# A change to a kernel

A Trainium2 kernel in raw Bass. Each change is traced through the code before it is run; then its result is given, and at the end why.

## The inputs

The reference program's inputs, by name, type and shape:

~~~text
x: float32 [8, 256, 512]
cond_2048: float32 [8, 512]
L0_cond_W_emb: float32 [512, 1024]
L0_cond_b_emb: float32 [1024]
L0_cond_g_norm: float32 [512]
L0_cond_W_qkv: float32 [512, 1536]
L0_cond_g_q: float32 [32]
L0_cond_g_k: float32 [32]
L0_cond_W_out: float32 [512, 512]
L0_ffn_norm_w: float32 [512]
L0_ffn_gate_w: float32 [32, 512]
L0_ffn_w13: float32 [32, 512, 512]
L0_ffn_w2: float32 [32, 256, 512]
L0_ffn_shared_gate_w: float32 [512, 256]
L0_ffn_shared_up_w: float32 [512, 256]
L0_ffn_shared_down_w: float32 [256, 512]
~~~

## The kernel

This version passes the check below. Parts that the changes do not touch are left out, as marked.

~~~python
from contextlib import ExitStack
import concourse.bass as bass
from concourse import mybir
F32 = mybir.dt.float32
F32R = mybir.dt.float32r
I32 = mybir.dt.int32
U32 = mybir.dt.uint32
ALU = mybir.AluOpType
ACT = mybir.ActivationFunctionType
AX_X = mybir.AxisListType.X
P = 128
NB, SEQ, D = 8, 256, 512
KC = D // P
HEADS, DH = 16, 32
TPB = SEQ // P
NT = NB * TPB
NTOK = NB * SEQ
HPC = P // DH
HPU = 2
UNITS = HEADS // HPU
BLK = HPU * TPB
E, I, TOPK = 32, 256, 4
# ... lines 23 to 29 stand in the diff
OBUF = 4
FIRST, LAST, MID1, MID2 = range(OBUF)
PIECE = D
PIECES = WN // PIECE
PIECES1 = W1N // PIECE
# ... lines 35 to 63 left out
def wait(eng, sem, value):
    if isinstance(value, int) and value <= 0:
        return
    eng.wait_ge(sem, value)
def adaln_moe_kernel(nc, x, cond, W_emb, b_emb, g_norm, W_qkv, g_q, g_k, W_out, norm_w, gate_w, w13, w2,
# ... lines 69 to 75 stand in the diff
    eo_t = eo_d.rearrange("(t p) d -> t p d", p=P)
    with ExitStack() as ctx:
        def sb(name, shape, dt=F32):
            return ctx.enter_context(nc.sbuf_tensor(name, shape, dt))
        def pb(name, shape):
            return ctx.enter_context(nc.psum_tensor(name, shape, F32))
        def sem(name):
            return ctx.enter_context(nc.semaphore(name))
        x_all = sb("x_all", [P, NT, D])
        wbuf = sb("wbuf", [P, WBUF, WN])
# ... lines 86 to 94 left out
        nw = sb("nw", [P, D])
        gate_rows = sb("gate_rows", [E, D])
        gateT = sb("gateT", [P, KC, E])
# ... lines 98 to 104 stand in the diff
        xsq = sb("xsq", [P, D])
        ssx = sb("ssx", [P, 2])
        rsx = sb("rsx", [P, 2])
        sq = sb("sq", [P, D])
# ... lines 109 to 112 left out
        kq_sb = sb("kq_sb", [P, 2, D])
# ... lines 114 to 128 left out
        idxf = sb("idxf", [P, TPB, TOPK])
        wexp = sb("wexp", [P, NT, TOPK])
        wsum = sb("wsum", [P, NT])
        wrec = sb("wrec", [P, NT])
        w_all = sb("w_all", [P, NT, TOPK])
        onehot = sb("onehot", [P, TPB, TOPK, E])
        mask = sb("mask", [P, TPB, E])
        cum = sb("cum", [P, TPB, E])
        posk = sb("posk", [P, TPB, TOPK])
# ... lines 138 to 147 stand in the diff
        idx_cur = sb("idx_cur", [P, CH], I32)
        scat_cur = sb("scat_cur", [P, TPB, TOPK], I32)
        tok_cur = sb("tok_cur", [P, TPB], I32)
        xT_hi = sb("xT_hi", [P, KC, P], F32R)
        xT_lo = sb("xT_lo", [P, KC, P], F32R)
        sg = sb("sg", [P, I])
        hid = sb("hid", [P, I])
        hidT_hi = sb("hidT_hi", [P, IC, P], F32R)
        hidT_lo = sb("hidT_lo", [P, IC, P], F32R)
        rows_c = wbuf[:, :, :].rearrange("p a n -> p (a n)")[:, 0:2 * 4 * D].rearrange("p (a k n) -> p a k n", a=2, k=4)
# ... lines 158 to 160 left out
        with ExitStack() as first_use:
            wqkv = early("wqkv", [P, KC, 3 * D])
            wout = early("wout", [P, KC, D])
            qk_hat = early("qk_hat", [P, 4, D])
            qT = early("qT", [P, TPB, KC, P])
            kT = early("kT", [P, KC, TPB, P])
            xs = early("xs", [P, 2, D])
            xmT = early("xmT", [P, 2, KC, P])
            v_next = early("v_next", [P, TPB, D])
            v_sb = early("v_sb", [P, TPB, D])
        wsplit = sb("wsplit", [P, 2, 2 * WN], F32R)
        xrows = sb("xrows", [P, CH, D])
        orow = sb("orow", [P, OBUF, D])
        rows_s = xrows[:, 0:2, :]
        psS = pb("psS", [P, 2, HPU, TPB, SEQ])
        psP = pb("psP", [P, 2, KC, P])
        psO = pb("psO", [P, D])
        psF = pb("psF", [P, D])
        psG1 = psS[:, 0, 0, :, :].rearrange("p a n -> p (a n)")
        psXT = psS[:, 0, 1, :, :].rearrange("p a (c n) -> p (a c) n", n=P)
        psG2 = psS[:, 1, 0, :, :].rearrange("p a n -> p (a n)")
        psHT = psS[:, 1, 1, 0, :].rearrange("p (c n) -> p c n", n=P)
        x_loaded = sem("x_loaded")
        emb_loaded, wemb_loaded, wqkv_loaded, wout_loaded = (sem(f"{n}_loaded") for n in ("emb", "wemb", "wqkv", "wout"))
        small_loaded, gate_loaded = sem("small_loaded"), sem("gate_loaded")
        zeros_set, ident_raw, consts_ready, table_cleared = sem("zeros_set"), sem("ident_raw"), sem("consts_ready"), sem("table_cleared")
        embT_ps, embT_sb, ss_ps, ss_added, mod_step, mod_ready = (sem(n) for n in ("embT_ps", "embT_sb", "ss_ps", "ss_added", "mod_step", "mod_ready"))
        gateT_ps, gateT_sb, wout_ready, gqk_step, nw_ready = (sem(n) for n in ("gateT_ps", "gateT_sb", "wout_ready", "gqk_step", "nw_ready"))
        xsq_done, rsx_done, xs_ready, xT_ps, xT_sb = (sem(n) for n in ("xsq_done", "rsx_done", "xs_ready", "xT_ps", "xT_sb"))
        kq_ps, kq_sq, kq_ss, kq_rs, kq_hat, v_ps, v_ready = (sem(n) for n in ("kq_ps", "kq_sq", "kq_ss", "kq_rs", "kq_hat", "v_ps", "v_ready"))
        kq_copied, h_copied, v_moved, qk_ps, qk_ready = (sem(n) for n in ("kq_copied", "h_copied", "v_moved", "qk_ps", "qk_ready"))
        scores_ready, max_ready, exp_done, sums_read = (sem(n) for n in ("scores_ready", "max_ready", "exp_done", "sums_read"))
        pT_ps, pT_sb0, pT_sb1, pv_done, probs_ready = (sem(n) for n in ("pT_ps", "pT_sb0", "pT_sb1", "pv_done", "probs_ready"))
        oT_ready, h_ps, hsq_done, rsh_done, xn_ready, h_added = (sem(n) for n in ("oT_ready", "h_ps", "hsq_done", "rsh_done", "xn_ready", "h_added"))
        nT_ps, nT_ready, rt_ps, lg_ready, xn_stored = (sem(n) for n in ("nT_ps", "nT_ready", "rt_ps", "lg_ready", "xn_stored"))
        top_done, rt_step, wexp_in, wexp_done, mask_ready, pos_ps, totals_ps, w_ready = (sem(n) for n in ("top_done", "rt_step", "wexp_in", "wexp_done", "mask_ready", "pos_ps", "totals_ps", "w_ready"))
        scat_ready, meta_ready, scattered, tab_loaded, tabf_ready, tabT_ps, idx_ready = (sem(n) for n in ("scat_ready", "meta_ready", "scattered", "tab_loaded", "tabf_ready", "tabT_ps", "idx_ready"))
        rows_in = [sem(f"rows_in{c}") for c in range(CH)]
        idx_copied, w_loaded = sem("idx_copied"), sem("w_loaded")
        xt_done, xTs_ready, g1_done, sg_ready, hid_ready, ht_done, hidT_ready, g2_done, orow_ready = (
            sem(n) for n in ("xt_done", "xTs_ready", "g1_done", "sg_ready", "hid_ready", "ht_done", "hidT_ready", "g2_done", "orow_ready"))
# ... lines 202 to 208 stand in the diff
        x_eps, h_eps, kq_eps = sem("x_eps"), sem("h_eps"), sem("kq_eps")
        w_hi, w_split, xhi_done, hhi_done = (sem(n) for n in ("w_hi", "w_split", "xhi_done", "hhi_done"))
        ws_loaded, eo_complete, gqk_ready, cum_ready, cum_next, slots_ready, cnt_step, w_step = (
            sem(n) for n in ("ws_loaded", "eo_complete", "gqk_ready", "cum_ready", "cum_next", "slots_ready", "cnt_step", "w_step"))
        block = ctx.enter_context(nc.Block())
        def batches(eng, body):
            body(0, True, False, False)
            with eng.Fori(1, NB - 2) as b:
                body(b, False, False, False)
# ... lines 218 to 227 stand in the diff
            return wbuf[:, f % WBUF, cols], wsplit[:, f % 2, cols], wsplit[:, f % 2, lows]
        HI_PIECES = (range(0, 3), range(3, 4), range(4, PIECES))
        LO_PIECES = (range(0, 2), range(2, 4), range(4, PIECES))
        NO_PIECES = ((), (), ())
# ... lines 232 to 234 left out
        def _(sp):
            sp.dma_start(x_all[:, 0:TPB, :], x_t[0:TPB].rearrange("t p d -> p t d")).then_inc(x_loaded, 16)
# ... lines 237 to 240 left out
            for b in range(1, NB):
                sp.wait_ge(x_loaded, 16 * b)
                sp.dma_start(x_all[:, TPB * b:TPB * (b + 1), :],
                             x_t[TPB * b:TPB * (b + 1)].rearrange("t p d -> p t d")).then_inc(x_loaded, 16)
            def load_expert(e):
                dst = wbuf[:, (e + 1) % WBUF, :]
                sp.dma_start(dst[:, 0:W1N].rearrange("p (k n) -> p k n", k=KC),
                             w13[e].rearrange("(k p) n -> p k n", p=P)).then_inc(w_loaded, 16)
# ... lines 249 to 264 stand in the diff
            with sp.Fori(0, NB) as b:
                for t in range(TPB):
                    sp.wait_ge(xn_ready, TPB * b + t + 1)
                    sp.dma_start(xn_t[TPB * b + t], xn[:, t, :]).then_inc(xn_stored, 16)
                    sp.wait_ge(xn_stored, 16 * (TPB * b + t + 1))
                    sp.sem_inc(xn_free, 1)
            sp.wait_ge(w_split, PIECES)
            sp.wait_ge(w_loaded, 64)
            load_expert(2)
# ... lines 274 to 326 stand in the diff
            def pool_wait(sem, value):
                wait(pool, sem, value)
                if not isinstance(value, int):
                    pool.sem_inc(pool_passed, 1)
            pool.memset(zeros_i[:, :], 0).then_inc(zeros_set, 1)
# ... lines 332 to 338 stand in the diff
            pool_wait(ident_raw, 5)
            pool.affine_select(out=ident[:, :], in_=ident[:, :], compare_op=ALU.not_equal, fill=1.0, base=0,
                               pattern=[[-1, P]], channel_multiplier=1).then_inc(consts_ready, 1)
            pool.affine_select(out=tri[:, :], in_=ones[:, :], compare_op=ALU.is_ge, fill=0.0, base=-1,
                               pattern=[[1, P]], channel_multiplier=-1).then_inc(consts_ready, 1)
# ... lines 344 to 381 left out
            def shared_rows(j):
                for c in range(CH):
                    if not (isinstance(j, int) and j == 0):
                        pool_wait(xt_done, (j - 1) * CH + c + 1)
                    pool.dma_start(xrows[:, c, :], xn_t[j * CH + c]).then_inc(rows_in[c], 16)
# ... lines 387 to 395 left out
            def body(b, first, last, before_last):
# ... lines 397 to 399 left out
                for u in range(UNITS):
# ... lines 401 to 407 left out
                    if last and u == 0:
                        pool_wait(v_ready, NT)
                        pool_wait(xn_stored, 16 * CH)
                        shared_rows(0)
            batches(pool, body)
            for t in range(TPB):
                product_rs("op", NB - 1, t)
            scatter(NB - 1)
# ... lines 416 to 434 stand in the diff
                    pool.indirect_dma_start(
                        out=xrows[:, c, :], out_offset=None, in_=xn_d,
                        in_offset=bass.IndirectOffsetOnAxis(ap=idx_cur[:, c:c + 1], axis=0)).then_inc(rows_in[c], 16)
                rows(0)
                rows(1)
                with pool.If(more_steps > 1):
                    rows(2)
                    with pool.If(more_steps > 2):
# ... lines 443 to 447 left out
            pool_wait(idx_ready, 1)
            pool_wait(meta_ready, 1)
            gather(0)
# ... lines 451 to 456 stand in the diff
                pool.tensor_copy(slot_cur[:, a, :], slot_i[:, tile, :]).then_inc(slot_copied, 1)
                pool_wait(slot_copied, tile + 1)
                for k in range(TOPK):
                    pool.indirect_dma_start(
                        out=rows_c[:, a, k, :], out_offset=None, in_=eo_d,
                        in_offset=bass.IndirectOffsetOnAxis(ap=slot_cur[:, a, k:k + 1], axis=0)).then_inc(rows_c_in[a], 16)
# ... lines 463 to 468 left out
        def _(pe):
# ... lines 470 to 496 left out
            def small(task, b, u, in_loop=True):
# ... lines 498 to 513 left out
                if kind == "pos":
                    wait(pe, cum_ready, b + off + 1)
                    dst = psP[:, bank, 0, 0:TPB * E]
# ... lines 517 to 559 left out
            before = []
            for kind, _, t in BIG[2:]:
                big((kind, 0, t), 0, before)
                before = [copy_of(kind, 0, t)]
# ... lines 564 to 566 left out
            def body(b, first, last, before_last):
                def transposed_probs(u):
# ... lines 569 to 574 left out
                    for kind, bb, t in held:
# ... lines 576 to 578 left out
                        done = {"xT": xT_sb, "nT": nT_ready, "qk": qk_ready, "rt": lg_ready}[kind]
# ... lines 580 to 621 left out
            pe.wait_ge(lg_ready, NT)
            pe.matmul(psP[:, 0, 0, 0:E], ones[:, :], cum[:, TPB - 1, :], start=True, stop=False)
            pe.matmul(psP[:, 0, 0, 0:E], ones[:, :], mask[:, TPB - 1, :], start=False, stop=True).then_inc(totals_ps, 1)
            def split_parts(x_hi, x_lo, base, n):
                for c in range(n):
                    hi, lo = slice(base + c * D, base + (c + 1) * D), slice(WN + base + c * D, WN + base + (c + 1) * D)
# ... lines 628 to 630 left out
            def step_gate_up(k, w):
                wait(pe, xTs_ready, k + 1)
# ... lines 633 to 640 stand in the diff
                    return
                wait(pe, hidT_ready, k + 1)
                wait(pe, orow_ready, k)
                for hT, cols, start, stop in split_parts(hidT_hi, hidT_lo, W1N, IC):
                    mm = pe.matmul(psG2, hT, w[:, cols], start=start, stop=stop)
                mm.then_inc(g2_done, 1)
            def step_hidden(k):
                wait(pe, hid_ready, k + 1)
                transposes(psHT, hid[:, :], k=IC).then_inc(ht_done, 1)
            def rest(k, k_before, rows, w_before, w_wait=None):
                if rows is not None:
                    step_rows(*rows)
                if w_wait is not None:
                    pe.wait_ge(w_split, w_wait)
                step_down(k_before, w_before)
                step_hidden(k)
            def weights(e):
                return wsplit[:, (e + 1) % 2, :], PIECES * (e + 2)
            def first_product(k, e):
# ... lines 660 to 709 stand in the diff
                tile = TPB * b + t
                wait(act, x_loaded, 16 * (b + 1))
                wait(act, rsx_done, tile - 1)
                wait(act, xsq_done, tile)
                act.activation(xsq[:, :], x_all[:, tile, :], ACT.Square, accum_out=ssx[:, t:t + 1]).then_inc(xsq_done, 1)
# ... lines 715 to 796 left out
            def weights_hi(f, i):
                raw, hi, _ = piece_of(f, i)
# ... lines 799 to 804 left out
            def rows_hi(k):
                act.wait_ge(xt_done, k + 1)
                act.activation(xT_hi[:, :, :], psXT, ACT.Copy).then_inc(xhi_done, 1)
            def out_rows(k, buf, stored):
                act.wait_ge(g2_done, k + 1)
                wait(act, orow_stored[buf], 16 * stored)
                act.activation(orow[:, buf, :], psG2, ACT.Copy).then_inc(orow_ready, 1)
            def front(k, more=True, split=None, pieces=()):
                act.wait_ge(g1_done, k + 1)
                act.activation(sg[:, :], psG1[:, 0:I], ACT.Silu).then_inc(sg_ready, 1)
                if more:
                    rows_hi(k + 1)
# ... lines 817 to 878 stand in the diff
                tile = TPB * b + t
                wait(dve, rsx_done, tile + 1)
                wait(dve, xT_ps, tile - 1)
                dve.tensor_scalar(xs[:, t, :], x_all[:, tile, :], rsx[:, t:t + 1], None, ALU.mult).then_inc(xs_ready, 1)
            def product_sums(kind, b, t):
                tile = TPB * b + t
                if kind == "op":
                    wait(dve, h_copied, tile + 1)
                    dve.tensor_tensor(x_all[:, tile, :], h_sb[:, t, :], x_all[:, tile, :], ALU.add).then_inc(h_added, 1)
# ... lines 888 to 950 left out
            def choose(b):
# ... lines 952 to 962 left out
                dve.tensor_tensor(wexp[:, bass.ds(tile0, TPB), :], top8[:, :, 0:TOPK], top8[:, :, 0:1].to_broadcast([P, TPB, TOPK]),
                                  ALU.subtract).then_inc(wexp_in, 1)
                wait(dve, rt_step, steps + 1)
# ... lines 966 to 972 stand in the diff
                dve.reduce_sum(mask[:, :, :], onehot[:, :, :, :].rearrange("p t k e -> p t e k"), AX_X).then_inc(mask_ready, 1)
                wait(dve, mask_ready, b + 1)
                wait(dve, cum_next, b + 1)
                dve.tensor_tensor(cum[:, 1, :], cum[:, 0, :], mask[:, 0, :], ALU.add).then_inc(cum_ready, 1)
            def place(b, bank):
                steps = ROUTE_STEPS * b
                wait(dve, pos_ps, b + 1)
                dve.tensor_tensor(onehot[:, :, :, :], onehot[:, :, :, :],
                                  psP[:, bank, 0, 0:TPB * E].rearrange("p (t e) -> p t e", e=E).unsqueeze(2).to_broadcast([P, TPB, TOPK, E]),
                                  ALU.mult).then_inc(rt_step, 1)
                if not (isinstance(b, int) and b == NB - 1):
                    dve.tensor_tensor(cum[:, 0, :], cum[:, 1, :], mask[:, 1, :], ALU.add).then_inc(cum_next, 1)
# ... lines 985 to 987 left out
                dve.tensor_scalar(over[:, :, :], posk[:, :, :], float(CAP), float(SKIP), ALU.is_ge, ALU.mult).then_inc(rt_step, 1)
                dve.tensor_scalar(posk[:, :, :], posk[:, :, :], float(CAP - 1), None, ALU.min).then_inc(rt_step, 1)
                wait(dve, rt_step, steps + 7)
                dve.scalar_tensor_tensor(out=slot[:, :, :], in0=idxf[:, :, :], scalar=float(CAP), in1=posk[:, :, :],
                                         op0=ALU.mult, op1=ALU.add).then_inc(rt_step, 1)
                wait(dve, rt_step, steps + 8)
# ... lines 994 to 1000 stand in the diff
                    wait(dve, scores_ready, n + 1)
                    wait(dve, exp_done, n - 1)
# ... lines 1003 to 1064 left out
            def hidden(k):
                wait(dve, sg_ready, k + 1)
                dve.tensor_tensor(hid[:, :], psG1[:, I:2 * I], sg[:, :], ALU.mult).then_inc(hid_ready, 1)
            def rows_lo(k):
                dve.wait_ge(xhi_done, k + 1)
                dve.tensor_tensor(xT_lo[:, :, :], psXT, xT_hi[:, :, :], ALU.subtract).then_inc(xTs_ready, 1)
            def front(k, more=True, split=None, pieces=()):
                hidden(k)
                if more:
# ... lines 1074 to 1136 stand in the diff
            dve.wait_ge(w_step, 1)
            dve.reciprocal(wrec[:, :], wsum[:, :]).then_inc(w_step, 1)
# ... lines 1139 to 1169 stand in the diff
def kernel(**inputs):
    import numpy as np
    from concourse import bacc
# ... lines 1173 to 1179 left out
    out = nc.dram_tensor("out_rows", (NB, SEQ, D), F32, kind="ExternalOutput").ap()
# ... lines 1181 to 1183 left out
~~~

## The check

Each version is built for the chip and then run in the instruction-level simulator with its race detector on. The run must end, and the outputs must be finite and agree with the reference within bounds. A version can fail by a data race, a semaphore race, a deadlock, NaN or inf, wrong values, a read of memory that it has not written, or a refusal by the build. The simulator fills memory that was never written with NaN and refuses most reads of bytes that still belong to an earlier tile.

## Change 1, to the kernel above

~~~diff
--- before.py
+++ after.py
@@ -23,7 +23,8 @@
 IC = I // P
 CAP = 2 * NTOK * TOPK // E
 CH = CAP // P
-SH = NTOK // CAP
+SF = 2
+SR = NT - SF * CH
 W1N, W2N = KC * 2 * I, IC * D
 WN = W1N + W2N
 WBUF = 3
@@ -69,7 +70,7 @@
                      w_gate, w_up, w_down, out):
     xn_d = nc.dram_tensor("xn_scratch", [NTOK, D], F32).ap()
     tab_d = nc.dram_tensor("slot_table", [E * CAP, 1], I32).ap()
-    eo_d = nc.dram_tensor("expert_rows", [NTOK + E * CAP, D], F32).ap()
+    eo_d = nc.dram_tensor("expert_rows", [E * CAP, D], F32).ap()
     x_t = x.rearrange("b (t p) d -> (b t) p d", p=P)
     out_t = out.rearrange("b (t p) d -> (b t) p d", p=P)
     xn_t = xn_d.rearrange("(t p) d -> t p d", p=P)
@@ -98,7 +99,7 @@
         ident = sb("ident", [P, P])
         tri = sb("tri", [P, P])
         ones = sb("ones", [P, P])
-        iota_e = sb("iota_e", [P, E])
+        iota_e = sb("iota_e", [P, E + 1])
         tok_id = sb("tok_id", [P, NT], I32)
         zeros_f = sb("zeros_f", [P, 2, D])
         zeros_i = sb("zeros_i", [P, P], I32)
@@ -138,10 +139,10 @@
         over = sb("over", [P, TPB, TOPK])
         slot = sb("slot", [P, TPB, TOPK])
         slot_i = sb("slot_i", [P, NT, TOPK], I32)
-        cnt = sb("cnt", [1, 3, 2, E])
-        cnt_sum = sb("cnt_sum", [1, 2, E])
-        meta_f = sb("meta_f", [1, E, 4])
-        meta = sb("meta", [1, E, 4], I32)
+        cnt = sb("cnt", [1, 3, 2, E + 1])
+        cnt_sum = sb("cnt_sum", [1, E + 1])
+        meta_f = sb("meta_f", [1, E + 1, 4])
+        meta = sb("meta", [1, E + 1, 4], I32)
         tab_i = sb("tab_i", [P, P], I32)
         tab_f = sb("tab_f", [P, P])
         idx_all = sb("idx_all", [P, P], I32)
@@ -202,7 +203,7 @@
         orow_stored = [sem(f"orow_stored{i}") for i in range(OBUF)]
         slot_copied, acc_step, acc_done = sem("slot_copied"), sem("acc_step"), sem("acc_done")
         rows_c_in = [sem(f"rows_c_in{a}") for a in range(2)]
-        rows_s_in = [sem(f"rows_s_in{a}") for a in range(2)]
+        rows_rear = [sem(f"rows_rear{c}") for c in range(CH)]
         out_stored = sem("out_stored")
         eo_zeroed, pool_passed, xn_free = sem("eo_zeroed"), sem("pool_passed"), sem("xn_free")
         dve_passed = sem("dve_passed")
@@ -218,10 +219,10 @@
             body(NB - 2, False, False, True)
             body(NB - 1, False, True, False)
         def steps_of(eng, e):
-            before = eng.value_load(meta[0:1, e, 0:1], min_val=SH * CH - 1, max_val=(SH + E) * CH)
-            return before, before + 1, eng.value_load(meta[0:1, e, 1:2], min_val=1, max_val=CH - 1)
-        def loads_of(eng, e, c):
-            return eng.value_load(meta[0:1, e, c:c + 1], min_val=SH - 1, max_val=SH + E)
+            before = eng.value_load(meta[0:1, e, 0:1], min_val=SF * CH - 1, max_val=(SF + E) * CH)
+            return before, before + 1, eng.value_load(meta[0:1, e, 1:2], min_val=0, max_val=CH - 1)
+        def extra_before(eng, e, c):
+            return eng.value_load(meta[0:1, e, c:c + 1], min_val=0, max_val=E)
         def piece_of(f, i):
             cols = slice(i * PIECE, (i + 1) * PIECE)
             lows = slice(WN + i * PIECE, WN + (i + 1) * PIECE)
@@ -249,16 +250,18 @@
                 sp.dma_start(dst[:, W1N:WN].rearrange("p (k n) -> p k n", k=IC),
                              w2[e].rearrange("(k p) n -> p k n", p=P)).then_inc(w_loaded, 16)
             sp.wait_ge(ss_ps, 1)
-            w1_shared = wbuf[:, 0, 0:W1N].rearrange("p (k n) -> p k n", k=KC)
-            sp.dma_start(w1_shared[:, :, 0:I], w_gate.rearrange("(k p) n -> p k n", p=P)).then_inc(ws_loaded, 16)
-            sp.dma_start(w1_shared[:, :, I:2 * I], w_up.rearrange("(k p) n -> p k n", p=P)).then_inc(ws_loaded, 16)
-            sp.dma_start(wbuf[:, 0, W1N:WN].rearrange("p (k n) -> p k n", k=IC),
-                         w_down.rearrange("(k p) n -> p k n", p=P)).then_inc(ws_loaded, 16)
+            def load_shared():
+                w1_shared = wbuf[:, 0, 0:W1N].rearrange("p (k n) -> p k n", k=KC)
+                sp.dma_start(w1_shared[:, :, 0:I], w_gate.rearrange("(k p) n -> p k n", p=P)).then_inc(ws_loaded, 16)
+                sp.dma_start(w1_shared[:, :, I:2 * I], w_up.rearrange("(k p) n -> p k n", p=P)).then_inc(ws_loaded, 16)
+                sp.dma_start(wbuf[:, 0, W1N:WN].rearrange("p (k n) -> p k n", k=IC),
+                             w_down.rearrange("(k p) n -> p k n", p=P)).then_inc(ws_loaded, 16)
+            load_shared()
             load_expert(0)
             sp.wait_ge(w_loaded, 32)
             load_expert(1)
             sp.wait_ge(zeros_set, 2)
-            eo_cap = eo_d[NTOK:NTOK + E * CAP, :].rearrange("(e c p) d -> e p c d", c=CH, p=P)
+            eo_cap = eo_d.rearrange("(e c p) d -> e p c d", c=CH, p=P)
             with sp.Fori(0, E) as e:
                 sp.dma_start(eo_cap[e, :, 2:CH, :], zeros_f[:, :, :]).then_inc(eo_zeroed, 16)
             sp.wait_ge(eo_zeroed, 16 * E)
@@ -274,53 +277,48 @@
             def store(step, row_tile, buf):
                 sp.wait_ge(orow_ready, step + 1)
                 sp.dma_start(eo_t[row_tile], orow[:, buf, :]).then_inc(orow_stored[buf], 16)
-            def shared(j):
-                for c, buf in enumerate((FIRST, MID1, MID2, LAST)):
-                    store(j * CH + c, j * CH + c, buf)
             def expert(e, fetch):
-                j = SH + e
                 before, s, more_steps = steps_of(sp, e)
                 if fetch:
                     sp.wait_ge(w_split, PIECES * (e + 2))
                     sp.wait_ge(w_loaded, 32 * (e + 3))
                     load_expert(e + WBUF)
-                store(s, j * CH, FIRST)
+                store(s, e * CH, FIRST)
                 with sp.If(more_steps > 1):
-                    store(s + 1, j * CH + 1, MID1)
+                    store(s + 1, e * CH + 1, MID1)
                     with sp.If(more_steps > 2):
-                        store(s + 2, j * CH + 2, MID2)
+                        store(s + 2, e * CH + 2, MID2)
                     with sp.Else():
                         pass
                 with sp.Else():
                     pass
-                store(s + more_steps, j * CH + more_steps, LAST)
-            shared(0)
-            with sp.Fori(1, SH) as j:
-                shared(j)
+                return s + more_steps, e * CH + more_steps
             sp.wait_ge(meta_ready, 1)
             with sp.Fori(0, E - WBUF) as e:
-                expert(e, True)
-            for e in range(E - WBUF, E):
-                expert(e, False)
+                store(*expert(e, True), LAST)
+            sp.wait_ge(w_split, PIECES * (E - WBUF + 2))
+            load_shared()
+            for e in range(E - WBUF, E - 1):
+                store(*expert(e, False), LAST)
+            last_of_all = expert(E - 1, False)
+            before_rear = sp.value_load(meta[0:1, E, 0:1], min_val=SF * CH - 1, max_val=(SF + E) * CH)
+            stored_mids = [extra_before(sp, E, c) for c in (2, 3)]
+            def load_rows(i):
+                sp.wait_ge(xt_done, before_rear + 1 + max(0, i - CH + 1))
+                sp.dma_start(xrows[:, i % CH, :], xn_t[SF * CH + i]).then_inc(rows_rear[i % CH], 16)
+            for i in range(CH):
+                load_rows(i)
+            store(*last_of_all, LAST)
             for buf in (FIRST, LAST):
-                sp.wait_ge(orow_stored[buf], 16 * (SH + E))
-            mids = [loads_of(sp, E - 1, c) + 1 for c in (2, 3)]
-            for buf, count in zip((MID1, MID2), mids):
+                sp.wait_ge(orow_stored[buf], 16 * E)
+            for buf, count in zip((MID1, MID2), stored_mids):
                 sp.wait_ge(orow_stored[buf], 16 * count)
                 sp.sem_inc(eo_complete, 1)
-            def load_shared(tile, a):
-                sp.dma_start(rows_s[:, a, :], eo_t[tile]).then_inc(rows_s_in[a], 16)
-            for a in range(2):
-                load_shared(a, a)
-            def finish(i, more):
-                for a in range(2):
-                    sp.wait_ge(acc_done, 2 * i + a + 1)
-                    sp.dma_start(out_t[2 * i + a], x_all[:, 2 * i + a, :]).then_inc(out_stored, 16)
-                    if more:
-                        load_shared(2 * i + 2 + a, a)
-            with sp.Fori(0, NT // 2 - 1) as i:
-                finish(i, True)
-            finish(NT // 2 - 1, False)
+            for i in range(CH, SR):
+                load_rows(i)
+            with sp.Fori(0, NT) as tile:
+                sp.wait_ge(acc_done, tile + 1)
+                sp.dma_start(out_t[tile], x_all[:, tile, :]).then_inc(out_stored, 16)
             sp.wait_ge(out_stored, 16 * NT)
         @block.gpsimd
         def _(pool):
@@ -332,7 +330,7 @@
             pool.memset(zeros_f[:, :, :], 0.0).then_inc(zeros_set, 1)
             pool.memset(ident[:, :], 0.0).then_inc(ident_raw, 1)
             pool.memset(ones[:, :], 1.0).then_inc(ident_raw, 1)
-            pool.iota(iota_e[:, :], [[1, E]], base=0, channel_multiplier=0,
+            pool.iota(iota_e[:, :], [[1, E + 1]], base=0, channel_multiplier=0,
                       allow_small_or_imprecise_dtypes=True).then_inc(ident_raw, 1)
             pool.iota(tok_id[:, :], [[P, NT]], base=0, channel_multiplier=1).then_inc(ident_raw, 1)
             pool.memset(minus_half[:, :], -0.5).then_inc(ident_raw, 1)
@@ -416,19 +414,17 @@
             shared_rows(1)
             pool_wait(scattered, 16 * NT * TOPK)
             pool.dma_start(tab_i[:, :], tab_d.rearrange("(p n) a -> p (n a)", p=P)).then_inc(tab_loaded, 16)
-            for j in range(2, SH):
-                shared_rows(j)
             def gather(e):
                 for c in range(CH):
-                    loads = SH + e if c < 2 or isinstance(e, int) else loads_of(pool, e - 1, c) + 1
+                    loads = e + SF if c < 2 else extra_before(pool, e, c) + SF
                     pool_wait(rows_in[c], 16 * loads)
                 pool.tensor_copy(idx_cur[:, :], idx_all[:, bass.ds(e * CH, CH)]).then_inc(idx_copied, 1)
                 pool_wait(idx_copied, e + 1)
                 if isinstance(e, int) and e == 0:
-                    prev = (SH - 1) * CH - 1
+                    prev = (SF - 1) * CH - 1
                 else:
-                    prev = pool.value_load(meta[0:1, e - 1, 0:1], min_val=SH * CH - 1, max_val=(SH + E) * CH)
-                before = pool.value_load(meta[0:1, e, 0:1], min_val=SH * CH - 1, max_val=(SH + E) * CH)
+                    prev = pool.value_load(meta[0:1, e - 1, 0:1], min_val=SF * CH - 1, max_val=(SF + E) * CH)
+                before = pool.value_load(meta[0:1, e, 0:1], min_val=SF * CH - 1, max_val=(SF + E) * CH)
                 more_steps = pool.value_load(meta[0:1, e, 1:2], min_val=1, max_val=CH - 1)
                 def rows(c):
                     pool_wait(xt_done, (prev + c + 2) if c < 2 else before + 1)
@@ -451,6 +447,7 @@
             with pool.Fori(1, E) as e:
                 gather(e)
             pool_wait(eo_complete, 2)
+            pool_wait(w_split, PIECES * (E + 2))
             def gather_slots(i, a, tile):
                 if i is not None:
                     pool_wait(acc_done, 2 * i + a + 1)
@@ -633,8 +630,8 @@
                 for xT, cols, start, stop in split_parts(xT_hi, xT_lo, 0, KC):
                     mm = pe.matmul(psG1, xT, w[:, cols], start=start, stop=stop)
                 mm.then_inc(g1_done, 1)
-            def step_rows(c, count):
-                wait(pe, rows_in[c], 16 * count)
+            def step_rows(c, count, loaded=rows_in):
+                wait(pe, loaded[c], 16 * count)
                 transposes(psXT, xrows[:, c, :]).then_inc(xt_done, 1)
             def step_down(k, w):
                 if isinstance(k, int) and k < 0:
@@ -660,50 +657,52 @@
                 w, split = weights(e)
                 pe.wait_ge(w_split, split - PIECES + PIECES1)
                 step_gate_up(k, w)
-            def shared(j_before, last):
+            def shared(k, nxt, w_before=None):
                 w = wsplit[:, 0, :]
-                j = j_before + 1
-                for c in range(CH):
-                    k = j_before * CH + (CH + c)
-                    step_gate_up(k, w)
-                    nxt = (c + 1, j + 1) if c < CH - 1 else (None if last else (0, j + 2))
-                    rest(k, j_before * CH + (CH + c - 1), nxt, w)
+                step_gate_up(k, w)
+                rest(k, k - 1, nxt, w)
             def expert(e, last):
                 before, s, more_steps = steps_of(pe, e)
                 w, split = weights(e)
                 w_before = wsplit[:, e % 2, :]
-                rest(s, before, (1, SH + e + 1), w_before)
+                rest(s, before, (1, e + (SF + 1)), w_before)
                 step_gate_up(s + 1, w)
                 with pe.If(more_steps > 1):
-                    rest(s + 1, s, (2, loads_of(pe, e, 2) + 1), w, split)
+                    rest(s + 1, s, (2, extra_before(pe, e, 2) + (SF + 1)), w, split)
                     step_gate_up(s + 2, w)
                     with pe.If(more_steps > 2):
-                        rest(s + 2, s + 1, (3, loads_of(pe, e, 3) + 1), w)
+                        rest(s + 2, s + 1, (3, extra_before(pe, e, 3) + (SF + 1)), w)
                         step_gate_up(s + 3, w)
                     with pe.Else():
                         pass
                 with pe.Else():
                     pass
                 k = s + more_steps
-                rest(k, before + more_steps, None if last else (0, SH + e + 2), w, split)
-                if last:
-                    step_down(k, w)
-                else:
-                    first_product(k + 1, e + 1)
+                rest(k, before + more_steps, (0, 1, rows_rear) if last else (0, e + (SF + 2)), w, split)
+                first_product(k + 1, e + 1)
+            def rear():
+                before, k, _ = steps_of(pe, E)
+                w, split = weights(E)
+                for i in range(SR):
+                    nxt = ((i + 1) % CH, (i + 1) // CH + 1, rows_rear) if i + 1 < SR else None
+                    rest(k + i, before + i, nxt, w if i else wsplit[:, E % 2, :], None if i == 0 else split)
+                    if i + 1 < SR:
+                        step_gate_up(k + i + 1, w)
+                step_down(k + (SR - 1), w)
             step_rows(0, 1)
             pe.wait_ge(w_split, PIECES)
-            shared(-1, False)
-            with pe.Fori(0, SH - 2) as j_before:
-                shared(j_before, False)
-            shared(SH - 2, True)
+            for k in range(SF * CH):
+                c, j = (k + 1) % CH, (k + 1) // CH
+                shared(k, (c, j + 1) if k + 1 < SF * CH else None)
             pe.wait_ge(tabf_ready, 1)
             pe.transpose(psP[:, 0, 0, :], tab_f[:, :], ident[:, :]).then_inc(tabT_ps, 1)
             pe.wait_ge(meta_ready, 1)
-            step_rows(0, SH + 1)
-            first_product(SH * CH, 0)
+            step_rows(0, SF + 1)
+            first_product(SF * CH, 0)
             with pe.Fori(0, E - 1) as e:
                 expert(e, False)
             expert(E - 1, True)
+            rear()
         @block.scalar
         def _(act):
             def input_square(b, t):
@@ -817,62 +816,68 @@
                 for i in pieces:
                     weights_hi(split, i)
             def back(k, k_before, buf, stored, split=None, pieces=()):
-                if buf is not None:
+                if buf is None:
+                    if not (isinstance(k, int) and k == 0):
+                        act.wait_ge(g2_done, k)
+                else:
                     out_rows(k_before, buf, stored)
                 act.wait_ge(ht_done, k + 1)
                 act.activation(hidT_hi[:, :, :], psHT, ACT.Copy).then_inc(hhi_done, 1)
                 for i in pieces:
                     weights_hi(split, i)
-            def expert(e, last):
+            def expert(e, first, last):
                 before, s, more_steps = steps_of(act, e)
-                pieces, f = (NO_PIECES, None) if last else (HI_PIECES, e + 2)
-                if not last:
+                f = e + 2
+                if last:
+                    act.wait_ge(ws_loaded, 96)
+                else:
                     act.wait_ge(w_loaded, 32 * f)
-                back(s, before, LAST, e + (SH - 1), f, pieces[0])
+                if first:
+                    back(s, before, None, 0, f, HI_PIECES[0])
+                else:
+                    back(s, before, LAST, e - 1, f, HI_PIECES[0])
                 with act.If(more_steps > 1):
-                    front(s + 1, True, f, pieces[1])
-                    back(s + 1, s, FIRST, SH + e, f, pieces[2])
-                    mid1 = loads_of(act, e, 2)
+                    front(s + 1, True, f, HI_PIECES[1])
+                    back(s + 1, s, FIRST, e, f, HI_PIECES[2])
+                    mid1 = extra_before(act, e, 2)
                     with act.If(more_steps > 2):
-                        mid2 = loads_of(act, e, 3)
+                        mid2 = extra_before(act, e, 3)
                         front(s + 2)
                         back(s + 2, s + 1, MID1, mid1)
-                        front(s + 3, not last)
+                        front(s + 3)
                         back(s + 3, s + 2, MID2, mid2)
                     with act.Else():
-                        front(s + 2, not last)
+                        front(s + 2)
                         back(s + 2, s + 1, MID1, mid1)
                 with act.Else():
-                    front(s + 1, not last, f, pieces[1])
-                    back(s + 1, s, FIRST, SH + e, f, pieces[2])
-                if last:
-                    out_rows(s + more_steps, LAST, SH + e)
-                else:
-                    front(s + more_steps + 1)
-            def shared(j_before, first_expert):
-                if first_expert:
-                    act.wait_ge(w_loaded, 32)
-                for c, buf in enumerate((LAST, FIRST, MID1, MID2)):
-                    k = j_before * CH + (CH + c)
-                    pieces = HI_PIECES if first_expert else NO_PIECES
-                    front(k, not (first_expert and c == CH - 1), 1, pieces[1] if c == 1 else ())
-                    if isinstance(k, int) and k == 0:
-                        buf = None
-                    back(k, j_before * CH + (CH + c - 1), buf, j_before + 1 if c else j_before, 1,
-                         pieces[2 * c] if c < 2 else ())
+                    front(s + 1, True, f, HI_PIECES[1])
+                    back(s + 1, s, FIRST, e, f, HI_PIECES[2])
+                front(s + more_steps + 1)
+            def shared(k, pieces_front=(), pieces_back=()):
+                front(k, k + 1 < SF * CH, 1, pieces_front)
+                back(k, k - 1, None, 0, 1, pieces_back)
+            def rear():
+                before, k, _ = steps_of(act, E)
+                for i in range(SR):
+                    back(k + i, before + i, None if i else LAST, E - 1)
+                    if i + 1 < SR:
+                        front(k + i + 1, i + 2 < SR)
             rows_hi(0)
-            shared(-1, False)
+            for k in range((SF - 1) * CH):
+                shared(k)
             act.wait_ge(wexp_in, NB)
             act.activation(wexp[:, :, :], wexp[:, :, :], ACT.Exp).then_inc(wexp_done, 1)
-            with act.Fori(0, SH - 2) as j_before:
-                shared(j_before, False)
-            shared(SH - 2, True)
-            rows_hi(SH * CH)
+            act.wait_ge(w_loaded, 32)
+            for c in range(CH):
+                shared((SF - 1) * CH + c, HI_PIECES[1] if c == 1 else (), HI_PIECES[2 * c] if c < 2 else ())
+            rows_hi(SF * CH)
             act.wait_ge(meta_ready, 1)
-            front(SH * CH)
-            with act.Fori(0, E - 1) as e:
-                expert(e, False)
-            expert(E - 1, True)
+            front(SF * CH)
+            expert(0, True, False)
+            with act.Fori(1, E - 1) as e:
+                expert(e, False, False)
+            expert(E - 1, False, True)
+            rear()
         @block.vector
         def _(dve):
             def input_scale(b, t):
@@ -966,7 +971,7 @@
                 dve.tensor_copy(idxf[:, :, :], idx8[:, :, 0:TOPK]).then_inc(rt_step, 1)
                 wait(dve, rt_step, steps + 2)
                 dve.tensor_tensor(onehot[:, :, :, :].rearrange("p t k e -> p (t k) e"),
-                                  iota_e[:, :].unsqueeze(1).to_broadcast([P, TPB * TOPK, E]),
+                                  iota_e[:, 0:E].unsqueeze(1).to_broadcast([P, TPB * TOPK, E]),
                                   idxf[:, :, :].rearrange("p t k -> p (t k)").unsqueeze(2).to_broadcast([P, TPB * TOPK, E]),
                                   ALU.is_equal).then_inc(rt_step, 1)
                 wait(dve, rt_step, steps + 3)
@@ -994,7 +999,7 @@
                 wait(dve, scattered, 16 * TPB * TOPK * b)
                 dve.tensor_tensor(scat_cur[:, :, :], slot[:, :, :], over[:, :, :], ALU.add).then_inc(scat_ready, 1)
                 dve.tensor_copy(tok_cur[:, :], tok_id[:, bass.ds(TPB * b, TPB)]).then_inc(scat_ready, 1)
-                dve.tensor_scalar(slot_i[:, bass.ds(TPB * b, TPB), :], slot[:, :, :], float(NTOK), None, ALU.add).then_inc(slots_ready, 1)
+                dve.tensor_copy(slot_i[:, bass.ds(TPB * b, TPB), :], slot[:, :, :]).then_inc(slots_ready, 1)
             def body(b, first, last, before_last):
                 def row_max(u):
                     n = UNITS * b + u
@@ -1074,63 +1079,85 @@
                     rows_lo(k + 1)
                 for i in pieces:
                     weights_lo(split, i)
-            def back(k, split=None, pieces=()):
+            def add_shared(k, tile):
+                dve.wait_ge(g2_done, k + 1)
+                dve.wait_ge(h_added, tile + 1)
+                dve.tensor_tensor(x_all[:, tile, :], psG2, x_all[:, tile, :], ALU.add).then_inc(orow_ready, 1)
+            def back(k, split=None, pieces=(), add=None):
+                if add is not None:
+                    add_shared(*add)
                 dve.wait_ge(hhi_done, k + 1)
                 dve.tensor_tensor(hidT_lo[:, :, :], psHT, hidT_hi[:, :, :], ALU.subtract).then_inc(hidT_ready, 1)
                 for i in pieces:
                     weights_lo(split, i)
-            rows_lo(0)
-            def expert(e, last):
+            def shared(k, pieces_front=(), pieces_back=()):
+                front(k, k + 1 < SF * CH, 1, pieces_front)
+                back(k, 1, pieces_back, (k - 1, k - 1) if k else None)
+            def expert(e, first):
                 before, s, more_steps = steps_of(dve, e)
-                pieces, f = (NO_PIECES, None) if last else (LO_PIECES, e + 2)
-                back(s, f, pieces[0])
+                f = e + 2
+                back(s, f, LO_PIECES[0], (SF * CH - 1, SF * CH - 1) if first else None)
                 with dve.If(more_steps > 1):
-                    front(s + 1, True, f, pieces[1])
-                    back(s + 1, f, pieces[2])
+                    front(s + 1, True, f, LO_PIECES[1])
+                    back(s + 1, f, LO_PIECES[2])
                     with dve.If(more_steps > 2):
                         front(s + 2)
                         back(s + 2)
                     with dve.Else():
                         pass
-                    front(s + more_steps, not last)
+                    front(s + more_steps)
                     back(s + more_steps)
                 with dve.Else():
-                    front(s + 1, not last, f, pieces[1])
-                    back(s + 1, f, pieces[2])
-                if not last:
-                    front(s + more_steps + 1)
-            def shared(j, first_expert):
-                for c in range(CH):
-                    pieces = LO_PIECES if first_expert else NO_PIECES
-                    front(j * CH + c, not (first_expert and c == CH - 1), 1, pieces[1] if c == 1 else ())
-                    back(j * CH + c, 1, pieces[2 * c] if c < 2 else ())
-            shared(0, False)
+                    front(s + 1, True, f, LO_PIECES[1])
+                    back(s + 1, f, LO_PIECES[2])
+                front(s + more_steps + 1)
+            def combine(tile, a, loads):
+                dve.wait_ge(rows_c_in[a], 16 * TOPK * loads)
+                for k in range(TOPK):
+                    if k:
+                        wait(dve, acc_step, (TOPK - 1) * tile + k)
+                    add = dve.scalar_tensor_tensor(out=x_all[:, tile, :], in0=rows_c[:, a, k, :], scalar=w_all[:, tile, k:k + 1],
+                                                   in1=x_all[:, tile, :], op0=ALU.mult, op1=ALU.add)
+                    add.then_inc(acc_step if k < TOPK - 1 else acc_done, 1)
+            def rear():
+                before, k, _ = steps_of(dve, E)
+                for i in range(SR):
+                    back(k + i, add=(before + i, SF * CH + i - 1) if i else None)
+                    if i + 1 < SR:
+                        front(k + i + 1, i + 2 < SR)
+                    combine(i, i % 2, i // 2 + 1)
+                add_shared(before + SR, NT - 1)
+                dve.wait_ge(orow_ready, k + SR)
+            rows_lo(0)
+            for k in range((SF - 1) * CH):
+                shared(k)
             dve.wait_ge(totals_ps, 1)
             total = psP[0:1, 0, 0, 0:E]
-            dve.tensor_scalar(cnt[:, 0, 0, :], total, float(2 * P), None, ALU.is_gt).then_inc(cnt_step, 1)
-            dve.tensor_scalar(cnt[:, 0, 1, :], total, float(3 * P), None, ALU.is_gt).then_inc(cnt_step, 1)
-            dve.wait_ge(cnt_step, 2)
-            dve.tensor_tensor(cnt_sum[:, 0, :], cnt[:, 0, 0, :], cnt[:, 0, 1, :], ALU.add).then_inc(cnt_step, 1)
-            src, dst, spare, done = cnt[:, 0, :, :], cnt[:, 1, :, :], cnt[:, 2, :, :], 3
+            dve.memset(cnt[:, 0, :, 0:1], 0.0).then_inc(cnt_step, 1)
+            dve.memset(meta_f[:, E, 1:2], 0.0).then_inc(cnt_step, 1)
+            dve.tensor_scalar(cnt[:, 0, 0, 1:E + 1], total, float(2 * P), None, ALU.is_gt).then_inc(cnt_step, 1)
+            dve.tensor_scalar(cnt[:, 0, 1, 1:E + 1], total, float(3 * P), None, ALU.is_gt).then_inc(cnt_step, 1)
+            dve.wait_ge(cnt_step, 4)
+            dve.scalar_tensor_tensor(out=meta_f[:, 0:E, 1], in0=cnt[:, 0, 0, 1:E + 1], scalar=1.0, in1=cnt[:, 0, 1, 1:E + 1],
+                                     op0=ALU.add, op1=ALU.add).then_inc(cnt_step, 1)
+            src, dst, spare, done = cnt[:, 0, :, :], cnt[:, 1, :, :], cnt[:, 2, :, :], 5
             sh = 1
-            while sh < E:
+            while sh < E + 1:
                 dve.wait_ge(cnt_step, done)
                 dve.tensor_copy(dst[:, :, 0:sh], src[:, :, 0:sh]).then_inc(cnt_step, 1)
-                dve.tensor_tensor(dst[:, :, sh:E], src[:, :, sh:E], src[:, :, 0:E - sh], ALU.add).then_inc(cnt_step, 1)
+                dve.tensor_tensor(dst[:, :, sh:E + 1], src[:, :, sh:E + 1], src[:, :, 0:E + 1 - sh], ALU.add).then_inc(cnt_step, 1)
                 done += 2
                 src, dst, spare = dst, spare, src
                 sh *= 2
             dve.wait_ge(cnt_step, done)
-            dve.tensor_scalar(meta_f[:, :, 1], cnt_sum[:, 0, :], 1.0, None, ALU.add).then_inc(cnt_step, 1)
-            dve.tensor_scalar(meta_f[:, :, 2:4].rearrange("p e k -> p k e"), src, float(SH - 1), None, ALU.add).then_inc(cnt_step, 1)
-            dve.tensor_tensor(cnt_sum[:, 1, :], src[:, 0, :], src[:, 1, :], ALU.add).then_inc(cnt_step, 1)
+            dve.tensor_copy(meta_f[:, :, 2:4].rearrange("p e k -> p k e"), src).then_inc(cnt_step, 1)
+            dve.tensor_tensor(cnt_sum[:, :], src[:, 0, :], src[:, 1, :], ALU.add).then_inc(cnt_step, 1)
+            dve.wait_ge(cnt_step, done + 2)
+            dve.scalar_tensor_tensor(out=cnt_sum[:, :], in0=iota_e[0:1, :], scalar=2.0, in1=cnt_sum[:, :],
+                                     op0=ALU.mult, op1=ALU.add).then_inc(cnt_step, 1)
             dve.wait_ge(cnt_step, done + 3)
-            dve.scalar_tensor_tensor(out=cnt_sum[:, 1, :], in0=iota_e[0:1, :], scalar=2.0, in1=cnt_sum[:, 1, :],
-                                     op0=ALU.mult, op1=ALU.add).then_inc(cnt_step, 1)
+            dve.tensor_scalar(meta_f[:, :, 0], cnt_sum[:, :], float(SF * CH - 1), None, ALU.add).then_inc(cnt_step, 1)
             dve.wait_ge(cnt_step, done + 4)
-            dve.scalar_tensor_tensor(out=meta_f[:, :, 0], in0=cnt_sum[:, 1, :], scalar=float(SH * CH - 1), in1=cnt_sum[:, 0, :],
-                                     op0=ALU.add, op1=ALU.subtract).then_inc(cnt_step, 1)
-            dve.wait_ge(cnt_step, done + 5)
             dve.tensor_copy(meta[:, :, :], meta_f[:, :, :]).then_inc(meta_ready, 1)
             dve.wait_ge(wexp_done, 1)
             dve.reduce_sum(wsum[:, :], wexp[:, :, :], AX_X).then_inc(w_step, 1)
@@ -1139,31 +1166,24 @@
             dve.wait_ge(w_step, 2)
             dve.tensor_tensor(w_all[:, :, :], wexp[:, :, :], wrec[:, :].unsqueeze(2).to_broadcast([P, NT, TOPK]),
                               ALU.mult).then_inc(w_ready, 1)
-            with dve.Fori(1, SH - 1) as j:
-                shared(j, False)
-            shared(SH - 1, True)
+            for c in range(CH):
+                shared((SF - 1) * CH + c, LO_PIECES[1] if c == 1 else (), LO_PIECES[2 * c] if c < 2 else ())
             dve.wait_ge(tab_loaded, 16)
             dve.tensor_copy(tab_f[:, :], tab_i[:, :]).then_inc(tabf_ready, 1)
             dve.wait_ge(tabT_ps, 1)
             dve.tensor_copy(idx_all[:, :], psP[:, 0, 0, :]).then_inc(idx_ready, 1)
-            rows_lo(SH * CH)
+            rows_lo(SF * CH)
             dve.wait_ge(meta_ready, 1)
-            front(SH * CH)
-            with dve.Fori(0, E - 1) as e:
+            front(SF * CH)
+            expert(0, True)
+            with dve.Fori(1, E) as e:
                 expert(e, False)
-            expert(E - 1, True)
             dve.wait_ge(w_ready, 1)
-            with dve.Fori(0, NT // 2) as i:
+            dve.wait_ge(orow_ready, SF * CH)
+            rear()
+            with dve.Fori(SR // 2, NT // 2) as i:
                 for a in range(2):
-                    tile = 2 * i + a
-                    dve.wait_ge(rows_s_in[a], 16 * (i + 1))
-                    dve.tensor_tensor(x_all[:, tile, :], x_all[:, tile, :], rows_s[:, a, :], ALU.add).then_inc(acc_step, 1)
-                    dve.wait_ge(rows_c_in[a], 16 * TOPK * (i + 1))
-                    for k in range(TOPK):
-                        dve.wait_ge(acc_step, TOPK * tile + k + 1)
-                        add = dve.scalar_tensor_tensor(out=x_all[:, tile, :], in0=rows_c[:, a, k, :], scalar=w_all[:, tile, k:k + 1],
-                                                       in1=x_all[:, tile, :], op0=ALU.mult, op1=ALU.add)
-                        add.then_inc(acc_step if k < TOPK - 1 else acc_done, 1)
+                    combine(2 * i + a, a, i + 1)
 _INS = ["x", "cond_2048", "L0_cond_W_emb", "L0_cond_b_emb", "L0_cond_g_norm", "L0_cond_W_qkv", "L0_cond_g_q", "L0_cond_g_k",
         "L0_cond_W_out", "L0_ffn_norm_w", "L0_ffn_gate_w", "L0_ffn_w13", "L0_ffn_w2", "L0_ffn_shared_gate_w",
         "L0_ffn_shared_up_w", "L0_ffn_shared_down_w"]
~~~

### Trace

1. The hunks in order.
- Constants: `SH` becomes `SF = 2`, `SR = 16 - 8 = 8`; CH is 4.
- `eo_d` loses its NTOK shared rows.
- `iota_e`, `cnt`, `cnt_sum`, `meta_f` and `meta` grow to E+1 = 33 entries.
- `rows_s_in` becomes `rows_rear[0..3]`; `loads_of` becomes `extra_before`.
- SP: shared weights load twice, shared stores go, and rear rows load into `xrows`.
- Pool: the slot counts change, `shared_rows(2..3)` go, and a `w_split` wait is added.
- PE, ACT, DVE: eight front tiles, 32 experts, eight rear tiles. DVE adds psG2 into `x_all` and increments `orow_ready`.
- DVE: new prefix sums, plain `slot_i`, and `combine`.

2. Does the metadata scan give right values? Two memsets and two comparisons make `cnt_step` 4, and the next op makes 5 = `done`. Shifts 1, 2, 4, 8, 16, 32 run six rounds, so `done` is 17. The last round handles column 32 with `src[:, :, 0:1]`. The copy and add give 19, the iota op 20, the offset 21, each met by its wait. Column 0 is zero by memset, so column e counts extras before e. With `2*e + 7` added, `meta[0,0]` is 7 and `meta[E,0]` is at most 135, inside 136. `meta_f[:, E, 1:2]` is memset and columns 2:4 are copied, so all 33x4 entries are written. The operands are legal: one PSUM input at most.

3. Do the weight slots line up? Expert e is f = e+1; the rear is f = 33, with `wbuf` slot 0 and `wsplit` slot 1. Slot 0 last held f = 30, and SP waits for `PIECES * 31`, which covers f = 0..30. ACT's last expert waits `ws_loaded` 96 = 6 DMAs x 16. `weights(E)` selects `wsplit` 1 and the preceding expert has 0. `rows_c` covers 4096 elements, slot 0 and 1024 of slot 1; Pool's `pool_wait(w_split, PIECES * (E + 2))` closes that reuse.

4. Can two engines' increments of `orow_ready` confuse a wait? Steps 0..7 are drained by DVE, 8..before_rear by ACT, the rest by DVE. PE's `wait(pe, orow_ready, k)` precedes product k, and each drain waits for its own `g2_done`. Only one increment can be outstanding, so the sequence is unique.

5. Is `hidT_hi` overwritten early where nothing is evacuated by ACT? For k = 1, `act.wait_ge(g2_done, k)` requires product 0 complete. For expert 0, k = 8 requires product 7. In rear i = 3 it requires k+3. DVE follows through `hhi_done`. That reuse is ordered.

6. Could the rear deadlock? SP waits `xt_done` at before_rear+1 for rows 0..3, then issues all four before `store(*last_of_all, LAST)`. PE's `rest` for the last expert uses `(0, 1, rows_rear)`, and the rear asks for 1, 2, 3, then count 2 of buffers 0..3. Row 4 waits for the first rear transpose. DVE's first `combine` needs Pool's gathers, which need `eo_complete`; that needs ACT's drain of the last expert, and PE supplies its product without DVE's combine. No cycle appears.

7. Is `combine` ordered? Tile 0 gives `acc_step` 1, 2, 3 and then `acc_done`; tile 1 starts its internal waits at 4. Tiles 0..7 follow `dve.wait_ge(orow_ready, SF * CH)`, and tiles 8..15 follow the wait for k+SR. Both `x_all` updates are covered.

8. The removed shared work also removed waits. What orders `xn_d` stores before Pool's reads? SP does `sp.dma_start(xn_t[TPB * b + t], ...)` and alone waits for `xn_stored` to reach 256 in the printed code. Pool waits only for `16 * CH` = 64 before `shared_rows(0)`. An `xn` buffer with two slots plus `xn_free` would order stores through tile 13 before tile 15's normalization, so tiles 4..7 in `shared_rows(1)` can be covered. Tiles 14 and 15 have no later reuse of `xn`.

9. How were tiles 14 and 15 covered before? Old `shared_rows(3)` waited for `xt_done` 9..12. Reaching those rows required ACT to drain step 4 into FIRST, with `wait(act, orow_stored[buf], 16)`. SP issues that first store only after its `xn` loop, having waited through `xn_stored` 256. Hence the buffer-reuse chain supplied the ordering indirectly.

10. Does a replacement chain reach new `gather(0)`? Front outputs now go to `x_all`: ACT's back has `buf is None` and no `orow_stored` wait. Pool waits `rows_in` 32, `idx_ready`, `meta_ready`, and with prev = 3, `xt_done` 5 and 6, then 8 for the other buffers. `idx_ready` comes through `tab_loaded`, which is Pool's own DMA after `scattered`. The weights for f = 1 need `w_loaded` 32, issued by SP before the `xn` loop. Expert 2's load follows that loop but is not needed here. None of these paths passes SP's wait for tile 15.

11. Is the access really conflicting? `in_=xn_d` in the gather names the table of all tokens, so the indices in `idx_cur` may pick rows 1792..2047, while SP's HBM writes of tiles 14 and 15 may still be in flight. The Trainium skill's DMA page says that a DMA reading what an earlier one wrote must await the earlier completion semaphore; different queues give no order. Much PE work lies between, but elapsed work is not a wait. The bodies of `scatter` and `product_rs` are left out. `product_rs("op", ...)` supplies the scale and precedes the last normalization, while `scatter(NB - 1)` could in principle hold a wait, which is not shown.

12. Do later experts recover? Expert 1 reuses FIRST with stored count 1, which places SP past the loop, so gathers that wait for a result behind that reuse are ordered. The exposed reads are the early ones, those of `gather(0)` and `gather(1)` among them.

13. The metadata, slots, weight reuse and rear dependencies check out. The ranking finding is the missing order between the last `xn_stored` completions and `gather(0)`. Values would probably be right in simulated time, so the detector should report it first as a DRAM race. The remaining doubt is a wait in an omitted helper.

Verdict before the run: it fails with a data race (chance of passing: 39 in 100).

### Result

The version deadlocked.

~~~text
DeadlockException: Deadlock detected!
simulate(): machine quiescent with 16 timeline(s) still parked — deadlock:
  Core 0: PE waits for SP, SP waits for ACT, ACT waits for PE.
  The program has branches, so an instruction said to be still to come may never run.
  Core 0: PE is stuck at I-3403 (Matmult, kernel.py:469): rows_rear0 (Sem198) is 0 and must be >= 16. SP I-431 (DMACopy, kernel.py:308) would add 16, but comes 15 instructions after I-390, where SP is stuck; 1 more instruction would add to it.
  Core 0: SP is stuck at I-390 (DMACopy, kernel.py:279): orow_ready (Sem188) is 91 and must be >= 92. ACT I-4962 (Activation, kernel.py:810) would add 1, but comes 2 instructions after 
~~~

## Trying a fix

PE is parked on `rows_rear0`, 0 of 16; SP on `orow_ready`, 91 of 92. The message is cut in SP's entry. The last expert's final `rest(k, before + more_steps, (0, 1, rows_rear), ...)` transposes rear row 0 before `step_down(k - 1)`. Products through k - 2 are drained, giving k - 1 = 91, so k is 92. ACT needs product 91 before its 92nd increment. SP's `expert(E - 1, False)` stores everything up to step k - 1 before returning, whatever `more_steps` is, and only then come the `load_rows` calls. The change deferred only the LAST store, one too few. Rear row 0 must be loaded before any store that needs product k - 1. Moving the whole last expert's stores behind the four loads covers all three branches.

~~~diff
--- before.py
+++ after.py
@@ -301,5 +301,4 @@
             for e in range(E - WBUF, E - 1):
                 store(*expert(e, False), LAST)
-            last_of_all = expert(E - 1, False)
             before_rear = sp.value_load(meta[0:1, E, 0:1], min_val=SF * CH - 1, max_val=(SF + E) * CH)
             stored_mids = [extra_before(sp, E, c) for c in (2, 3)]
@@ -309,5 +308,5 @@
             for i in range(CH):
                 load_rows(i)
-            store(*last_of_all, LAST)
+            store(*expert(E - 1, False), LAST)
             for buf in (FIRST, LAST):
                 sp.wait_ge(orow_stored[buf], 16 * E)
~~~

The loads wait only for `xt_done` through step k. Reaching it needs no store of the last expert, because each `orow` buffer is drained once per expert and waits only for earlier experts' stores. PE then transposes row 0 and supplies product k - 1, and the delayed stores run. Three loaded values now stay live across the branches, a small risk. The larger doubt is the `xn_d` order named in steps 8 to 12, which this patch leaves as it was. Chance of passing: 77 in 100.

The patched version passed the check.

The pass confirms the cycle and its cure; the patched version was not run on a chip. More is held back than the cycle needs: of the stores that the patch moves, only that of step k - 1 had to follow row 0's load, but with `more_steps` above 1 the earlier stores now wait too. Two phrases of the try need correcting: the MID buffers are drained at most once per expert, not once, and the 92nd increment is the 92nd of `orow_ready`, whose first eight come from DVE, not ACT's own 92nd. The `xn_d` order of steps 8 to 12 is unchanged and was not tested alone.

## Why change 1 failed

The rule that decides the case: a queue runs its waits in order, so a load that a consumer awaits must not stand behind a wait for a result that the consumer gives later. It follows from the order of `sp.wait_ge` in `store` and of `step_rows` before `step_down` in `rest`.

Before the change PE's last expert passed `None if last` and waited for no further rows, and the earlier rows came from Pool's queue, which waits for the last expert's stores only through `eo_complete`, after the last of those gathers.

A chip would hang too (not run): the DMA page of the Trainium skill puts a DMA's semaphore wait on the issuing sequencer, and its hang guide names unsatisfiable waits as a cause.

The trace in hindsight. Step 6 asked the right question and closed it wrongly. It said that SP "issues all four before `store(*last_of_all, LAST)`", taking that store for the only one in the way. It did not open `expert`, whose body runs `store(s, e * CH, FIRST)` and possibly one or both MID stores, nor set the order inside `rest` against them. With `more_steps` equal to 1 the FIRST store is already the one that closes the cycle; with more, the last MID store is. All of those lines are printed. Step 13 repeats the error where it says that the rear dependencies check out.

Steps 8 to 13 ranked a DRAM race between the `xn` stores of tiles 14 and 15 and `gather(0)` first. The failing run reported none, and the patched version keeps the quoted `pool_wait(xn_stored, 16 * CH)` and gather lines and passed the race detector. The race has no support from either run; neither settles the chip. The absence of a wait among the printed lines was weighed above a cycle that every link of can be read in print.

To carry over. When a load is moved onto a queue that holds other waits, expand every helper called before it and check that none of the waits ahead of it is for a result that the consumer produces only after waiting for the load.
